# A change to a kernel

A Trainium2 kernel in raw Bass. Each change is traced through the code before it is run; then its result is given, and at the end why.

## The inputs

The reference program's inputs, by name, type and shape:

~~~text
x: float32 [128, 64, 256]
adj: float32 [64, 64]
L0_gnn_W1: float32 [512, 256]
L0_gnn_b1: float32 [512]
L0_gnn_g1: float32 [512]
L0_gnn_be1: float32 [512]
L0_gnn_W2: float32 [256, 512]
L0_gnn_b2: float32 [256]
L0_gnn_g2: float32 [256]
L0_gnn_be2: float32 [256]
L1_gnn_Wc: float32 [256, 256]
L1_gnn_bc: float32 [256]
L1_gnn_g1: float32 [256]
L1_gnn_be1: float32 [256]
L1_gnn_Wq: float32 [256, 256]
L1_gnn_Wk: float32 [256, 256]
L1_gnn_Wv: float32 [256, 256]
L1_gnn_Wo: float32 [256, 256]
L1_gnn_bo: float32 [256]
L1_gnn_g2: float32 [256]
L1_gnn_be2: float32 [256]
L1_gnn_W1: float32 [256, 512]
L1_gnn_b1: float32 [512]
L1_gnn_W2: float32 [512, 256]
L1_gnn_b2: float32 [256]
L1_gnn_g3: float32 [256]
L1_gnn_be3: float32 [256]
L2_gnn_Wg0: float32 [256, 256]
L2_gnn_bg0: float32 [256]
L2_gnn_Wg1: float32 [256, 256]
L2_gnn_bg1: float32 [256]
L2_gnn_Wih: float32 [4, 1024, 256]
L2_gnn_Whh: float32 [4, 1024, 256]
L2_gnn_bih: float32 [4, 1024]
L2_gnn_bhh: float32 [4, 1024]
L3_gnn_W: float32 [256, 256]
L3_gnn_a: float32 [512, 1]
~~~

## The kernel

This version passes the check below. Parts that the changes do not touch are left out, as marked.

~~~python
from contextlib import ExitStack
import concourse.bass as bass
from concourse import mybir
F32 = mybir.dt.float32
F16 = mybir.dt.float16
ALU = mybir.AluOpType
ACT = mybir.ActivationFunctionType
AX = mybir.AxisListType
P = 128
BATCH, NODES, DIM = 128, 64, 256
HID = 2 * DIM
HEADS = 4
HEAD_DIM = DIM // HEADS
GATES = 4 * DIM
SKIPS = 4
KT = DIM // P
HT = HID // P
TILE = 512
BLK = TILE // P
TILE_BATCHES = TILE // NODES
TILES = BATCH * NODES // TILE
STREAMS = 2
ROUNDS = TILES // STREAMS
BANKS = 4
EPS = 1e-5
WSCALE = 256.0
UNSCALE = 1.0 / WSCALE
SQUARES = 4
SQUARINGS = SQUARES * (ROUNDS - 1)
MASK_L1, MASK_OFF, MASK_L3 = 1.0e9, 2.0e9, 1.0e30
# ... lines 31 to 35 left out
UNIT = 1408
STAGES = 2
# ... lines 38 to 49 left out
ROWS = ["bc", "g1", "be1", "bo", "g2", "be2", "b2", "g3", "be3", "bg0", "bg1"]
# ... lines 51 to 57 left out
PARTS = 2
# ... lines 59 to 83 left out
def parts(n):
    steps = rounds(n)
    part = -(-len(steps) // PARTS)
# ... lines 87 to 92 left out
HALVES = 2
HALF = BLK // HALVES
HTOK = TILE // HALVES
GATE_I, GATE_F, GATE_G, GATE_O = range(4)
# ... lines 97 to 102 left out
    p, step, first = CELLS[c]
# ... lines 104 to 120 left out
def build(nc, x, adj, adj_t, wpack, w3t, cols, rows, out):
    ctx = ExitStack()
    with ctx:
        def sb(name, shape, dt=F32):
            return ctx.enter_context(nc.sbuf_tensor(name, shape, dt))
        def sem(name):
            return ctx.enter_context(nc.semaphore(name))
# ... lines 128 to 132 left out
        row = sb("row", [P, len(ROWS), DIM])
        ident = sb("ident", [P, P])
        a_bd = sb("a_bd", [P, P])
        at_bd = sb("at_bd", [P, P])
        gcn_t = sb("gcn_t", [P, P])
        cheb_t = sb("cheb_t", [P, P])
        mask1 = sb("mask1", [P, P])
        mask3 = sb("mask3", [P, P])
        lstm_b = sb("lstm_b", [P, SKIPS * GATES // P])
        wa1 = sb("wa1", [P, 2, KT], F16)
        wa2 = sb("wa2", [P, 2, KT, P], F16)
        bn1 = sb("bn1", [P, 2, HT])
        bn2 = sb("bn2", [P, 2, KT])
        small = sb("small", [P, 64])
        setup = sb("setup", [P, 32])
        act_in = [sb(f"act_in_{s}", [P, KT, TILE]) for s in range(STREAMS)]
        xa = [sb(f"xa_{s}", [P, BLK, DIM]) for s in range(STREAMS)]
        t = [sb(f"t_{s}", [P, BLK, DIM]) for s in range(STREAMS)]
        x1 = [sb(f"x1_{s}", [P, BLK, DIM]) for s in range(STREAMS)]
        xb = [sb(f"xb_{s}", [P, BLK, DIM]) for s in range(STREAMS)]
        hl_a = [sb(f"hl_a_{s}", [P, 2, KT, TILE], F16) for s in range(STREAMS)]
        hl_b = [sb(f"hl_b_{s}", [P, 2, KT, TILE], F16) for s in range(STREAMS)]
        pool_mem = [sb(f"pool_mem_{s}", [P, 5 * KT * TILE]) for s in range(STREAMS)]
# ... lines 156 to 162 left out
        sums = sb("sums", [P, HALF * P], F16)
        gbias = sb("gbias", [P, 2, DIM], F16)
        ones_row = sb("ones_row", [P, P], F16)
        abias = sb("abias", [P, 2, DIM], F16)
# ... lines 167 to 169 left out
        bnst1 = sb("bnst1", [P, HT, TILES, 6])
        bnst2 = sb("bnst2", [P, KT, TILES, 6])
        ps = [ctx.enter_context(nc.psum_tensor(f"ps_{s}", [P, BANKS, 512], F32)) for s in range(STREAMS)]
        h_dram = nc.dram_tensor("h_scratch", [TILES, P, HT, TILE], F32, kind="Internal").ap()
        o_dram = nc.dram_tensor("o_scratch", [TILES, P, KT, TILE], F32, kind="Internal").ap()
        x_tiles = x.rearrange("(r s b2 b) n d -> r s (b n) b2 d", r=ROUNDS, s=STREAMS, b=P // NODES)
        out_tiles = out.rearrange("(r s b2 b) n d -> r s (b n) b2 d", r=ROUNDS, s=STREAMS, b=P // NODES)
        h_tiles = h_dram.rearrange("(r s) p m n -> r s p m n", s=STREAMS)
        o_tiles = o_dram.rearrange("(r s) p m n -> r s p m n", s=STREAMS)
# ... lines 179 to 182 left out
        def vec(name, m):
            return col[:, C_AT[name][0] + m:C_AT[name][0] + m + 1]
        def vecs(name):
            a, n = C_AT[name]
            return col[:, a:a + n]
# ... lines 188 to 202 left out
        h_in = [sems(f"h_in_{i}") for i in range(2)]
        x3_in = sems("x3_in")
        used = []
        with ExitStack() as pctx:
            def psem(name):
                used.append(pctx.enter_context(nc.semaphore(name)))
                return used[-1]
            def psems(name):
                return [psem(f"{name}_{s}") for s in range(STREAMS)]
            zeroed = psem("zeroed")
            adj_in = psem("adj_in")
            vec_in = psem("vec_in")
            row_in = psem("row_in")
            w_in = [psem(f"w_in_{b}") for b in range(STAGES)]
            unit_hi = psem("unit_hi")
            unit_lo = psem("unit_lo")
# ... lines 219 to 230 stand in the diff
            hid = [pool_mem[s][:, 0:HT * TILE].rearrange("p (m n) -> p m n", m=HT) for s in range(STREAMS)]
            stage = [pool_mem[b][:, HT * TILE:HT * TILE + UNIT] for b in range(STAGES)]
            first_hid = [pool_mem[s][:, HT * TILE:2 * HT * TILE].rearrange("p (m n) -> p m n", m=HT)
                         for s in range(STREAMS)]
            w3t_sb = t[0]
            ones = x1[0][:, 0, 0:P]
            scaled = x1[0][:, 1, 0:P]
            sym = x1[0][0:NODES, 2, 0:NODES]
# ... lines 239 to 244 stand in the diff
            rsum, csum, diag, deg, dinv = (setup[:, 8 + j:9 + j] for j in range(5))
            lam_r, lam_c = setup[:, 13:14], setup[:, 14:15]
# ... lines 247 to 255 stand in the diff
            def _(sp):
                sp.wait_ge(zeroed, 2)
                for b in range(2):
# ... lines 259 to 301 stand in the diff
                nc.gpsimd.memset(at_bd[:, :], 0.0).then_inc(zeroed, 1)
                nc.gpsimd.memset(ident[:, :], 0.0).then_inc(ident_ok, 1)
                nc.gpsimd.memset(ones, 1.0).then_inc(ident_ok, 1)
                nc.gpsimd.memset(nhalf[:, :], -0.5).then_inc(ident_ok, 1)
                nc.gpsimd.memset(zero[:, :], 0.0).then_inc(ident_ok, 1)
                pool.wait_ge(ident_ok, 4)
                nc.gpsimd.memset(sums[:, :], 0.0)
                nc.gpsimd.memset(gbias[:, :, :], 0.0)
                nc.gpsimd.memset(abias[:, :, :], 0.0)
                nc.gpsimd.memset(ones_row[:, :], 1.0)
                nc.gpsimd.affine_select(out=ident[:, :], in_=ident[:, :], compare_op=ALU.not_equal, fill=1.0, base=0,
# ... lines 313 to 324 stand in the diff
                def unit_high(r, b):
                    act.wait_ge(w_in[b], r * 16 + 16)
                    nc.scalar.activation(w_hi[:, bass.ds(r * (STAGES * UNIT) + b * UNIT, UNIT)], stage[b], ACT.Copy,
                                         scale=WSCALE).then_inc(unit_hi, 1)
                def agg_high(s, n):
                    act.wait_ge(agg_ps[s], n)
                    nc.scalar.copy(hl_a[s][:, 0, :, :], by_feature(s, 0)).then_inc(agg_hi[s], 1)
                def hid_bias(s, n):
                    act.wait_ge(hid_stored[s], n * 16 - 15)
                    act.wait_ge(hid_stats[s], n)
                    for m in range(HT):
# ... lines 336 to 343 stand in the diff
                    for s in range(STREAMS):
                        unit_high(r + 1, s)
                        hid_bias(s, r + 1)
                for s in range(STREAMS):
                    agg_high(s, ROUNDS)
                for s in range(STREAMS):
                    hid_bias(s, ROUNDS)
            @block.tensor
            def _(pe):
                pe.wait_ge(step, 6)
# ... lines 354 to 371 stand in the diff
                    pe.wait_ge(hid_out[s], n * HT - HT + 1)
                    for f in range(KT):
                        for b in range(BLK):
                            mm = nc.tensor.matmul(ps[s][:, f, b * P:(b + 1) * P], xa[s][:, b, f * P:(f + 1) * P],
                                                  gcn_t[:, :], start=True, stop=True)
                    mm.then_inc(agg_ps[s], 1)
                def hidden(s, n, ms):
                    agg = hl_a[s]
                    for m in ms:
                        if m == 0:
                            pe.wait_ge(agg_lo[s], n)
                        if hid_bank[s][m] in hid_bank[s][:m]:
                            pe.wait_ge(hid_out[s], n * HT - HT + 2)
                        for k in range(KT):
                            mm = product(ps[s][:, hid_bank[s][m], :], weight("l0_w1", k, m * P, P),
                                         (agg[:, 0, k, :], agg[:, 1, k, :]), k == 0, k == KT - 1)
                        mm.then_inc(hid_ps[s], 1)
                pe.wait_ge(step, 7)
                with pe.Fori(0, ROUNDS - 1) as r:
# ... lines 391 to 411 stand in the diff
                    nc.vector.scalar_tensor_tensor(w_lo[:, part], stage[b], WSCALE, w_hi[:, part], ALU.mult,
                                                   ALU.subtract).then_inc(unit_lo, 1)
                dve.wait_ge(adj_in, 64)
                dve.wait_ge(ident_ok, 5)
                nc.vector.reduce_sum(rsum, a_bd[:, :], axis=AX.X).then_inc(step, 1)
                nc.vector.reduce_sum(csum, at_bd[:, :], axis=AX.X).then_inc(step, 1)
                nc.vector.tensor_tensor_reduce(junk_full, a_bd[:, :], ident[:, :], 1.0, 0.0, ALU.mult, ALU.add,
                                               diag).then_inc(step, 1)
                dve.wait_ge(step, 3)
                nc.vector.scalar_tensor_tensor(deg, rsum, 1.0, csum, ALU.add, ALU.add).then_inc(step, 1)
                dve.wait_ge(step, 4)
                nc.vector.tensor_tensor(deg, deg, diag, ALU.subtract).then_inc(step, 1)
                dve.wait_ge(pow_ok, 1)
                nc.vector.tensor_tensor(junk_full, a_bd[:, :], ident[:, :], ALU.add).then_inc(sq_ready, 1)
                dve.wait_ge(sq_ready, 1)
# ... lines 427 to 482 stand in the diff
                        .then_inc(agg_lo[s], 1)
                def hid_stat(s, r, ms):
                    for m in ms:
                        dve.wait_ge(hid_out[s], r * HT + m + 2)
                        st = nc.vector.bn_stats(bnst1[:, m, bass.ds(r * STREAMS + s, 1), :]
                                                .rearrange("p o c -> p (o c)"), hid[s][:, m, :])
                    if HT - 1 in ms:
                        st.then_inc(hid_stats[s], 1)
                with dve.Fori(0, ROUNDS - 1) as r:
# ... lines 492 to 565 stand in the diff
                for done in used:
                    sp.sem_clear(done)
                def store(s, n):
# ... lines 569 to 578 stand in the diff
                            sp.wait_ge(rel_lo[s], (r * 2 + i - 1) * HT)
                            sp.dma_start(hid[i][s], h_tiles[bass.ds(r * 2 + i, 1), s].rearrange("o p m n -> (o p) m n"))\
# ... lines 581 to 591 stand in the diff
                    act.wait_ge(h_in[i][s], r * 16 + 16)
                    nc.scalar.activation(hid[i][s][:, 0, :], hid[i][s][:, 0, :], ACT.Identity, bias=bn1[:, 1, 0:1],
                                         scale=bn1[:, 0, 0:1]).then_inc(aff_act[s], 1)
# ... lines 595 to 603 left out
                def out_bias(s, n):
                    act.wait_ge(o_ps[s], n + 1)
                    act.wait_ge(o_stored[s], n * 16 - 15)
                    act.wait_ge(o_stats[s], n)
                    for m in range(KT):
                        nc.scalar.activation(act_in[s][:, m, :], ps[s][:, m, :], ACT.Identity, bias=vec("b2", m),
                                             scale=UNSCALE).then_inc(o_out[s], 1)
                for s in range(STREAMS):
                    nc.scalar.activation(small[:, 40 + s:41 + s], ident[:, 0:1], ACT.Copy).then_inc(o_out[s], 1)
# ... lines 613 to 632 left out
                    high(s, ROUNDS // 2 - 1, 1)
                    out_bias(s, ROUNDS - 1)
                for s in range(STREAMS):
# ... lines 636 to 642 stand in the diff
            def _(dve):
                for s in range(STREAMS):
                    nc.vector.memset(small[:, 42 + s:43 + s], 0.0).then_inc(o_stats[s], 1)
                    nc.vector.memset(small[:, 44 + s:45 + s], 0.0).then_inc(o_stored[s], 1)
                    nc.vector.memset(small[:, 46 + s:47 + s], 0.0).then_inc(o_ps[s], 1)
                def affine(s, r, i):
                    dve.wait_ge(h_in[i][s], r * 16 + 16)
                    for m in range(1, HT):
                        nc.vector.tensor_scalar(hid[i][s][:, m, :], hid[i][s][:, m, :], bn1[:, 0, m:m + 1],
                                                bn1[:, 1, m:m + 1], ALU.mult, ALU.add).then_inc(aff_dve[s], 1)
# ... lines 653 to 658 left out
                def out_stat(s, r):
                    for m in range(KT):
                        dve.wait_ge(o_out[s], r * KT + m + 2)
                        st = nc.vector.bn_stats(bnst2[:, m, bass.ds(r * STREAMS + s, 1), :]
                                                .rearrange("p o c -> p (o c)"), act_in[s][:, m, :])
                    st.then_inc(o_stats[s], 1)
# ... lines 665 to 669 left out
                with dve.Fori(0, ROUNDS // 2 - 1) as r:
# ... lines 671 to 675 left out
                    out_stat(1, r * 2)
                    affine(1, r + 1, 0)
                    low(0, r + 1, 0)
                    out_stat(0, r * 2 + 1)
                    affine(0, r + 1, 1)
                    low(1, r + 1, 0)
                    out_stat(1, r * 2 + 1)
                affine(1, ROUNDS // 2 - 1, 1)
# ... lines 684 to 704 stand in the diff
                def second(s, n):
                    pe.wait_ge(o_out[s], n * KT - KT + 1)
                    for k in range(HT):
                        pe.wait_ge(rel_lo[s], n * HT - (HT - 1 - k))
                        half = hl[s][k // KT]
                        for m in range(KT):
                            mm = product(ps[s][:, m, :], weight("l0_w2", k, m * P, P),
                                         (half[:, 0, k % KT, :], half[:, 1, k % KT, :]), k == 0, k == HT - 1)
# ... lines 713 to 716 left out
        with ExitStack() as pctx:
            def psems(name):
                return [pctx.enter_context(nc.semaphore(f"{name}_{s}")) for s in range(STREAMS)]
            class Signal:
                def __init__(self, name, order, ahead=0):
                    self.order = order.split()
                    self.ahead = ahead
                    self.sems = [[pctx.enter_context(nc.semaphore(f"{name}_{h}_{s}")) for h in range(HALVES)]
# ... lines 725 to 727 left out
                def at(self, s, n, h, which):
                    each = len(self.order)
                    return self.sems[s][h], n * each + self.ahead * each - (each - 1 - self.order.index(which))
                def before(self, s, n, h, which):
                    each = len(self.order)
                    return self.sems[s][h], n * each - (each - 1 - self.order.index(which))
            x_in = x3_in
            o_in, out_stored, y_ok = psems("o_in"), psems("out_stored"), psems("y_ok")
# ... lines 736 to 805 left out
            part = [[m[:, h * 2560:(h + 1) * 2560] for h in range(HALVES)] for m in mem]
# ... lines 807 to 833 left out
            def step_of(name):
                base, _, h = name.partition(".")
                return base, int(h or 0)
# ... lines 837 to 869 stand in the diff
            def _(pe):
                def turn_back(s, n, h, src, bank, which):
                    for b in range(HALF):
                        at_b = (h * HALF + b) * P
                        for f in range(KT):
                            mm = nc.tensor.transpose(tok(s, bank)[:, b, f * P:(f + 1) * P], src[:, f, at_b:at_b + P],
                                                     ident[:, :])
# ... lines 877 to 1080 left out
                with pe.Fori(1, ROUNDS) as r:
                    for some in parts(r):
                        with pe.Fori(0, 1):
                            for name, s, n in some:
                                run(name, s, n)
                for name, s, n in closing():
                    run(name, s, n)
# ... lines 1088 to 1094 stand in the diff
                def ln_apply(s, n, h):
                    act.wait_ge(*ln_out.at(s, n, h, "l3.nmr"))
                    for b in range(h * HALF, (h + 1) * HALF):
                        op = nc.scalar.activation(xb[s][:, b, :], t[s][:, b, :], ACT.Identity, bias=nmr[s][:, b:b + 1],
                                                  scale=rstd[s][:, b:b + 1])
                    op.then_inc(gat_ok.of(s, h), 1)
                def high(s, n, h, which):
                    src = fea(s, FEAT_BANK[which][h])
                    act.wait_ge(*feat_ps.at(s, n, h, which))
# ... lines 1104 to 1251 left out
            @block.vector
            def _(dve):
                for s in range(STREAMS):
                    for h in range(HALVES):
# ... lines 1256 to 1261 stand in the diff
                    nc.vector.memset(hold[:, held[0]:held[0] + 1], 0.0)
                    held[0] += 1
                def ln(s, n, h, j, last):
                    last.then_inc(ln_step.of(s, h), 1)
                    dve.wait_ge(*ln_step.at(s, n, h, f"{j}.t"))
                    for b in range(h * HALF, (h + 1) * HALF):
                        op = nc.vector.bn_stats(stats[s][:, b, :], t[s][:, b, :])
# ... lines 1269 to 1299 left out
                def add_y(s, n, h):
                    dve.wait_ge(x_in[s], n * 16)
# ... lines 1302 to 1305 left out
                def low(s, n, h, which):
                    dve.wait_ge(*feat_hi.at(s, n, h, which))
# ... lines 1308 to 1524 left out
~~~

## The check

Each version is built for the chip and then run in the instruction-level simulator with its race detector on. The run must end, and the outputs must be finite and agree with the reference within bounds. A version can fail by a data race, a semaphore race, a deadlock, NaN or inf, wrong values, a read of memory that it has not written, or a refusal by the build. The simulator fills memory that was never written with NaN and refuses most reads of bytes that still belong to an earlier tile. The race detector takes semaphore waits and drains, with what follows from them, as order. Queue order serves between TensorE's matmuls and transposes, except in the row-tile case below; on another engine it does not order a compute instruction's write after an earlier compute instruction's read, whatever the distance. It also counts as data races, when nothing orders them, two engines on one PSUM bank and 32-partition quadrant, reads included; two matmuls from different row tiles of one tiling mode into one bank and quadrant; and two Pool instructions in which different Q7 cores both read or both write the same 16 partitions, the cores being counted from each operand's start partition. A wait on an engine's compute instruction covers its earlier compute instructions. Most reads of SBUF or PSUM bytes last written under another tensor's name are refused, padding included.

## Change 1, to the kernel above

~~~diff
--- before.py
+++ after.py
@@ -219,12 +219,13 @@
             ident_ok = psem("ident_ok")
             step = psem("step")
             rows_ok = psem("rows_ok")
+            inv_ok = psem("inv_ok")
+            begun = psem("square_begun")
+            set_ok = psem("set_ok")
             pow_ok = psem("pow_ok")
             gcn_ps = psem("gcn_ps")
             sq_ps = psem("sq_ps")
             sq_ready = psem("sq_ready")
-            lam_ps = psem("lam_ps")
-            wa_ps = psem("wa_ps")
             x_in, agg_ps, agg_hi, agg_lo, hid_ps, hid_out, hid_stats, hid_stored = (
                 psems(n) for n in ("p1_x_in", "agg_ps", "agg_hi", "agg_lo", "hid_ps", "hid_out", "hid_stats", "hid_stored"))
             bn_step, bn_pow = psem("bn1_step"), psem("bn1_pow")
@@ -239,6 +240,7 @@
             powr = x1[0][0:NODES, 3, 0:NODES]
             junk = x1[1][0:NODES, 0, 0:NODES]
             junk_full = x1[1][:, 1, 0:P]
+            scaled_row = xb[1][:, :, :]
             tr_part = setup[0:NODES, 0:1]
             inv_tr = setup[0:NODES, 1:2]
             lam_part = setup[0:NODES, 2:4]
@@ -247,9 +249,8 @@
             lam_v = setup[:, 16:18]
             wa_f = setup[:, 20:20 + 2 * KT]
             spare = ps[1][:, BANKS - 1, :]
-            SUMS = spare[:, 2 * P:3 * P]
-            SQ, TR, LAM, WA, GCN = (spare[0:NODES, 0:NODES], spare[:, 64:65], spare[:, 66:68], spare[:, 72:72 + 2 * KT],
-                                    spare[:, P:2 * P])
+            SQ, TR, LAM, WA = spare[0:NODES, 0:NODES], spare[:, 64:65], spare[:, 66:68], spare[:, 72:72 + 2 * KT]
+            GCN, SUMS = (ps[0][:, BANKS - 1, j * P:(j + 1) * P] for j in range(2))
             hid_bank = [[2, 3, 0, 1], [2, 0, 1, 2]]
             block = pctx.enter_context(nc.Block())
             @block.sync
@@ -259,43 +260,42 @@
                     d = slice(b * NODES, (b + 1) * NODES)
                     sp.dma_start(a_bd[d, d], adj).then_inc(adj_in, 16)
                     sp.dma_start(at_bd[d, d], adj_t).then_inc(adj_in, 16)
+                for s in range(STREAMS):
+                    sp.dma_start(xa[s][:, :, :], x_tiles[1, s]).then_inc(x_in[s], 16)
+                sp.dma_start(stage[0], wpack[:, 0:UNIT]).then_inc(w_in[0], 16)
                 sp.dma_start(col[:, :], cols).then_inc(vec_in, 16)
+                sp.dma_start(stage[1], wpack[:, UNIT:2 * UNIT]).then_inc(w_in[1], 16)
                 sp.dma_start(w3t_sb[:, 0:KT, :], w3t).then_inc(vec_in, 16)
-                sp.dma_start(stage[0], wpack[:, 0:UNIT]).then_inc(w_in[0], 16)
-                for s in range(STREAMS):
-                    sp.dma_start(xa[s][:, :, :], x_tiles[0, s]).then_inc(x_in[s], 16)
-                sp.dma_start(stage[1], wpack[:, UNIT:2 * UNIT]).then_inc(w_in[1], 16)
                 sp.dma_start(row[:, :, :], rows.partition_broadcast(P)).then_inc(row_in, 16)
                 def store(s, n):
                     sp.wait_ge(hid_out[s], n * HT + 1)
-                    sp.dma_start(h_tiles[bass.ds(n - 1, 1), s].rearrange("o p m n -> (o p) m n"), hid[s])\
+                    sp.dma_start(h_tiles[bass.ds(n, 1), s].rearrange("o p m n -> (o p) m n"), hid[s])\
                         .then_inc(hid_stored[s], 16)
                 def load_unit(r, b):
                     sp.wait_ge(unit_lo, r * STAGES + b - (STAGES - 1))
                     sp.dma_start(stage[b], wpack[:, bass.ds(r * (STAGES * UNIT) + b * UNIT, UNIT)]).then_inc(w_in[b], 16)
-                def load_x(s, r):
+                def load_x(s, r, tile):
                     sp.wait_ge(agg_ps[s], r)
-                    sp.dma_start(xa[s][:, :, :], x_tiles[bass.ds(r, 1), s].rearrange("o p b d -> (o p) b d"))\
+                    sp.dma_start(xa[s][:, :, :], x_tiles[bass.ds(tile, 1), s].rearrange("o p b d -> (o p) b d"))\
                         .then_inc(x_in[s], 16)
                 for b in range(STAGES):
                     load_unit(1, b)
                 with sp.Fori(1, ROUNDS - 1) as r:
                     for s in range(STREAMS):
-                        load_x(s, r)
+                        load_x(s, r, r + 1)
                     for s in range(STREAMS):
                         load_unit(r + 1, s)
                         store(s, r)
                 for s in range(STREAMS):
-                    load_x(s, ROUNDS - 1)
-                for n in (ROUNDS - 1, ROUNDS):
-                    for s in range(STREAMS):
-                        store(s, n)
+                    load_x(s, ROUNDS - 1, 0)
+                for s in range(STREAMS):
+                    store(s, ROUNDS - 1)
                 for s in range(STREAMS):
                     sp.wait_ge(unit_lo, UNITS)
                     sp.wait_ge(hid_stored[s], 17)
-                    sp.dma_start(first_hid[s], h_tiles[0, s]).then_inc(h_in[0][s], 16)
-                for s in range(STREAMS):
-                    sp.wait_ge(hid_stored[s], 16 * ROUNDS + 1)
+                    sp.dma_start(first_hid[s], h_tiles[1, s]).then_inc(h_in[1][s], 16)
+                for s in range(STREAMS):
+                    sp.wait_ge(hid_stored[s], 16 * (ROUNDS - 1) + 1)
             @block.gpsimd
             def _(pool):
                 nc.gpsimd.memset(a_bd[:, :], 0.0).then_inc(zeroed, 1)
@@ -313,12 +313,46 @@
                                         pattern=[[-1, P]], channel_multiplier=1).then_inc(ident_ok, 1)
                 pool.wait_ge(step, 5)
                 nc.gpsimd.tensor_tensor(dinv, deg, nhalf[:, 0:1], ALU.pow).then_inc(pow_ok, 1)
-                pool.wait_ge(bn_step, HT + 1)
+                pool.wait_ge(adj_in, 64)
+                nc.gpsimd.tensor_scalar(mask1[:, :], a_bd[:, :], 0.0, MASK_L1, ALU.is_le, ALU.mult).then_inc(set_ok, 1)
+                nc.gpsimd.tensor_scalar(mask3[:, :], a_bd[:, :], 0.0, MASK_L3, ALU.is_equal, ALU.mult).then_inc(set_ok, 1)
+                pool.wait_ge(set_ok, 2)
+                nc.gpsimd.memset(mask1[0:NODES, NODES:P], MASK_OFF).then_inc(set_ok, 1)
+                pool.wait_ge(set_ok, 3)
+                nc.gpsimd.memset(mask1[NODES:P, 0:NODES], MASK_OFF).then_inc(set_ok, 1)
+                pool.wait_ge(set_ok, 4)
+                pool.wait_ge(vec_in, 32)
+                nc.gpsimd.tensor_tensor(lstm_b[:, :], vecs("bih"), vecs("bhh"), ALU.add).then_inc(set_ok, 1)
+                pool.wait_ge(set_ok, 5)
+                for g in (GATE_I, GATE_F, GATE_O):
+                    part = lstm_b[:, :].rearrange("p (w g k) -> p w g k", g=4, k=KT)[:, :, g, :]
+                    half = nc.gpsimd.tensor_scalar(part, part, 0.5, None, ALU.mult)
+                half.then_inc(set_ok, 1)
+                pool.wait_ge(set_ok, 6)
+                pool.wait_ge(row_in, 16)
+                g0 = ROWS.index("bg0")
+                for j, name in enumerate(("bo", "b2")):
+                    nc.gpsimd.tensor_scalar(scaled_row[:, j, :], row[:, ROWS.index(name), :], WSCALE, None, ALU.mult)
+                nc.gpsimd.tensor_scalar(scaled_row[:, 2:4, :], row[:, g0:g0 + 2, :], WSCALE, None, ALU.mult).then_inc(set_ok, 1)
+                pool.wait_ge(set_ok, 7)
+                done = 7
+                for p in (0, 32, 64):
+                    one = slice(p, p + 1)
+                    nc.gpsimd.tensor_copy(abias[one, :, :], scaled_row[one, 0:2, :]) if p < 64 else None
+                    nc.gpsimd.tensor_copy(gbias[one, :, :], scaled_row[one, 2:4, :]).then_inc(set_ok, 1)
+                    done += 1
+                    pool.wait_ge(set_ok, done)
+                one = slice(32, 33)
+                nc.gpsimd.tensor_tensor(abias[one, :, :], scaled_row[one, 0:2, :], abias[one, :, :], ALU.subtract)                    .then_inc(set_ok, 1)
+                pool.wait_ge(set_ok, done + 1)
+                one = slice(64, 65)
+                nc.gpsimd.tensor_tensor(gbias[one, :, :], scaled_row[one, 2:4, :], gbias[one, :, :], ALU.subtract)                    .then_inc(set_ok, 1)
+                pool.wait_ge(set_ok, done + 2)
+                pool.wait_ge(bn_step, 2 * HT + 1)
                 nc.gpsimd.tensor_tensor(small[:, 24:24 + HT], small[:, 16:16 + HT], nhalf[:, 0:HT], ALU.pow)\
                     .then_inc(bn_pow, 1)
             @block.scalar
             def _(act):
-                act.wait_ge(vec_in, 32)
                 act.wait_ge(ident_ok, 5)
                 for s in range(STREAMS):
                     nc.scalar.activation(small[:, 40 + s:41 + s], ident[:, 0:1], ACT.Copy).then_inc(hid_out[s], 1)
@@ -336,8 +370,15 @@
                         act.wait_ge(hid_ps[s], n * HT - (HT - 1 - m))
                         nc.scalar.activation(hid[s][:, m, :], ps[s][:, hid_bank[s][m], :], ACT.Identity,
                                              bias=vec("b1", m), scale=UNSCALE).then_inc(hid_out[s], 1)
-                for b in range(STAGES):
-                    unit_high(0, b)
+                unit_high(0, 0)
+                act.wait_ge(step, 7)
+                for j in range(HALF):
+                    part = slice(j * P, (j + 1) * P)
+                    nc.scalar.copy(sums[0:1, part], SUMS[0:1, :])
+                    nc.scalar.copy(sums[64:65, part], SUMS[64:65, :])
+                    nc.scalar.copy(sums[32:33, part], SUMS[32:33, :]).then_inc(rows_ok, 1)
+                unit_high(0, 1)
+                act.wait_ge(vec_in, 32)
                 with act.Fori(0, ROUNDS - 1) as r:
                     for s in range(STREAMS):
                         agg_high(s, r + 1)
@@ -354,18 +395,11 @@
                 pe.wait_ge(ident_ok, 5)
                 nc.tensor.transpose(GCN, scaled, ident[:, :])
                 nc.tensor.matmul(SUMS, ones, at_bd[:, :], start=True, stop=True).then_inc(gcn_ps, 1)
-                pe.wait_ge(vec_in, 32)
-                pe.wait_ge(unit_lo, 1)
-                for half in range(2):
-                    for kt in range(KT):
-                        for ot in range(KT):
-                            mm = nc.tensor.matmul(WA[:, half * KT + kt:half * KT + kt + 1],
-                                                  w3t_sb[:, ot, kt * P:(kt + 1) * P],
-                                                  vec("a", half * KT + ot), start=(ot == 0), stop=(ot == KT - 1))
-                mm.then_inc(wa_ps, 1)
-                def square(k):
-                    pe.wait_ge(sq_ready, k * 2 + 2)
-                    nc.tensor.matmul(TR, ones[0:NODES, :], tr_part, start=True, stop=True)
+                def square(j, which):
+                    pe.wait_ge(sq_ready, j * 3 + 2 + which)
+                    pe.sem_inc(begun, 1)
+                    if which == 0:
+                        nc.tensor.matmul(TR, ones[0:NODES, :], tr_part, start=True, stop=True)
                     nc.tensor.matmul(SQ, powr, powr, start=True, stop=True).then_inc(sq_ps, 1)
                 def aggregate(s, n):
                     pe.wait_ge(x_in[s], n * 16)
@@ -391,21 +425,28 @@
                     for s in range(STREAMS):
                         aggregate(s, r + 1)
                     for s in range(STREAMS):
-                        square(r * SQUARES + 2 * s)
                         hidden(s, r + 1, range(HT // 2))
-                        square(r * SQUARES + 2 * s + 1)
+                        square(r * STREAMS + s, 0)
                         hidden(s, r + 1, range(HT // 2, HT))
+                        square(r * STREAMS + s, 1)
                 for s in range(STREAMS):
                     aggregate(s, ROUNDS)
                 hidden(0, ROUNDS, range(HT))
-                pe.wait_ge(sq_ready, 2 * SQUARINGS + 3)
-                nc.tensor.matmul(LAM, ones[0:NODES, :], lam_part, start=True, stop=True).then_inc(lam_ps, 1)
+                pe.wait_ge(vec_in, 32)
+                pe.wait_ge(sq_ready, 3 * (SQUARINGS // 2) + 3)
+                nc.tensor.matmul(LAM, ones[0:NODES, :], lam_part, start=True, stop=True)
+                for half in range(2):
+                    for kt in range(KT):
+                        for ot in range(KT):
+                            nc.tensor.matmul(WA[:, half * KT + kt:half * KT + kt + 1], w3t_sb[:, ot, kt * P:(kt + 1) * P],
+                                             vec("a", half * KT + ot), start=(ot == 0), stop=(ot == KT - 1))
                 hidden(1, ROUNDS, range(HT))
             @block.vector
             def _(dve):
                 for s in range(STREAMS):
                     nc.vector.memset(small[:, 42 + s:43 + s], 0.0).then_inc(hid_stats[s], 1)
                     nc.vector.memset(small[:, 44 + s:45 + s], 0.0).then_inc(hid_stored[s], 1)
+                    nc.vector.memset(small[:, 46 + s:47 + s], 0.0).then_inc(h_in[0][s], 16)
                 def unit_low(r, b):
                     part = bass.ds(r * (STAGES * UNIT) + b * UNIT, UNIT)
                     dve.wait_ge(unit_hi, r * STAGES + b + 1)
@@ -427,56 +468,31 @@
                 nc.vector.tensor_scalar(scaled, junk_full, dinv, None, ALU.mult).then_inc(step, 1)
                 dve.wait_ge(gcn_ps, 1)
                 nc.vector.tensor_scalar(gcn_t[:, :], GCN, dinv, None, ALU.mult).then_inc(step, 1)
-                for j in range(HALF):
-                    part = slice(j * P, (j + 1) * P)
-                    nc.vector.tensor_copy(sums[0:1, part], SUMS[0:1, :])
-                    nc.vector.tensor_copy(sums[64:65, part], SUMS[64:65, :])
-                    nc.vector.tensor_copy(sums[32:33, part], SUMS[32:33, :]).then_inc(rows_ok, 1)
+                unit_low(0, 0)
+                nc.vector.tensor_tensor(sym, a_bd[0:NODES, 0:NODES], at_bd[0:NODES, 0:NODES], ALU.add).then_inc(step, 1)
+                dve.wait_ge(step, 8)
+                nc.vector.tensor_scalar(sym, sym, 0.5, None, ALU.mult).then_inc(step, 1)
+                dve.wait_ge(step, 9)
+                nc.vector.tensor_copy(powr, sym).then_inc(step, 1)
+                dve.wait_ge(step, 10)
+                nc.vector.tensor_tensor_reduce(junk, powr, powr, 1.0, 0.0, ALU.mult, ALU.add, tr_part)\
+                    .then_inc(sq_ready, 1)
                 for j in range(HALF):
                     part = slice(j * P, (j + 1) * P)
                     dve.wait_ge(rows_ok, j + 1)
-                    nc.vector.tensor_tensor(sums[32:33, part], SUMS[32:33, :], sums[32:33, part], ALU.subtract)\
-                        .then_inc(rows_ok, 1)
-                for b in range(STAGES):
-                    unit_low(0, b)
-                nc.vector.tensor_scalar(mask1[:, :], a_bd[:, :], 0.0, MASK_L1, ALU.is_le, ALU.mult).then_inc(step, 1)
-                nc.vector.tensor_scalar(mask3[:, :], a_bd[:, :], 0.0, MASK_L3, ALU.is_equal, ALU.mult).then_inc(step, 1)
-                dve.wait_ge(step, 9)
-                nc.vector.memset(mask1[0:NODES, NODES:P], MASK_OFF).then_inc(step, 1)
-                nc.vector.memset(mask1[NODES:P, 0:NODES], MASK_OFF).then_inc(step, 1)
-                dve.wait_ge(vec_in, 32)
-                nc.vector.tensor_tensor(lstm_b[:, :], vecs("bih"), vecs("bhh"), ALU.add).then_inc(step, 1)
-                dve.wait_ge(step, 12)
-                for g in (GATE_I, GATE_F, GATE_O):
-                    part = lstm_b[:, :].rearrange("p (w g k) -> p w g k", g=4, k=KT)[:, :, g, :]
-                    half = nc.vector.tensor_scalar(part, part, 0.5, None, ALU.mult)
-                half.then_inc(step, 1)
-                dve.wait_ge(wa_ps, 1)
-                nc.vector.tensor_scalar(wa_f, WA, WSCALE, None, ALU.mult).then_inc(step, 1)
-                dve.wait_ge(step, 14)
-                nc.vector.tensor_copy(wa1[:, 0, :], wa_f[:, 0:KT]).then_inc(step, 1)
-                nc.vector.tensor_copy(wa2[:, 0, :, :], wa_f[:, KT:2 * KT].unsqueeze(2).broadcast_to([P, KT, P]))\
-                    .then_inc(step, 1)
-                dve.wait_ge(step, 16)
-                nc.vector.tensor_tensor(wa1[:, 1, :], wa_f[:, 0:KT], wa1[:, 0, :], ALU.subtract).then_inc(step, 1)
-                nc.vector.tensor_tensor(wa2[:, 1, :, :], wa_f[:, KT:2 * KT].unsqueeze(2).broadcast_to([P, KT, P]),
-                                        wa2[:, 0, :, :], ALU.subtract).then_inc(step, 1)
-                nc.vector.tensor_tensor(sym, a_bd[0:NODES, 0:NODES], at_bd[0:NODES, 0:NODES], ALU.add).then_inc(step, 1)
-                dve.wait_ge(step, 19)
-                nc.vector.tensor_scalar(sym, sym, 0.5, None, ALU.mult).then_inc(step, 1)
-                dve.wait_ge(step, 20)
-                nc.vector.tensor_copy(powr, sym).then_inc(step, 1)
-                dve.wait_ge(step, 21)
-                nc.vector.tensor_tensor_reduce(junk, powr, powr, 1.0, 0.0, ALU.mult, ALU.add, tr_part)\
-                    .then_inc(sq_ready, 1)
-                def square(k):
-                    dve.wait_ge(sq_ps, k + 1)
-                    nc.vector.reciprocal(inv_tr, TR[0:NODES, :]).then_inc(step, 1)
-                    dve.wait_ge(step, k + 22)
-                    nc.vector.tensor_scalar(powr, SQ, inv_tr, None, ALU.mult).then_inc(sq_ready, 1)
-                    dve.wait_ge(sq_ready, k * 2 + 3)
-                    nc.vector.tensor_tensor_reduce(junk, powr, powr, 1.0, 0.0, ALU.mult, ALU.add, tr_part)\
-                        .then_inc(sq_ready, 1)
+                    nc.vector.tensor_tensor(sums[32:33, part], SUMS[32:33, :], sums[32:33, part], ALU.subtract)
+                unit_low(0, 1)
+                def square(j, which):
+                    dve.wait_ge(sq_ps, j * 2 + which + 1)
+                    if which == 0:
+                        nc.vector.reciprocal(inv_tr, TR[0:NODES, :]).then_inc(inv_ok, 1)
+                        dve.wait_ge(inv_ok, j + 1)
+                        nc.vector.tensor_scalar(powr, SQ, inv_tr, None, ALU.mult).then_inc(sq_ready, 1)
+                    else:
+                        nc.vector.tensor_copy(powr, SQ).then_inc(sq_ready, 1)
+                        dve.wait_ge(sq_ready, j * 3 + 4)
+                        nc.vector.tensor_tensor_reduce(junk, powr, powr, 1.0, 0.0, ALU.mult, ALU.add, tr_part)\
+                            .then_inc(sq_ready, 1)
                 def agg_low(s, n):
                     dve.wait_ge(agg_hi[s], n)
                     nc.vector.tensor_tensor(hl_a[s][:, 1, :, :], by_feature(s, 0), hl_a[s][:, 0, :, :], ALU.subtract)\
@@ -492,74 +508,45 @@
                     for s in range(STREAMS):
                         agg_low(s, r + 1)
                     for s in range(STREAMS):
-                        square(r * SQUARES + 2 * s)
                         unit_low(r + 1, s)
                         hid_stat(s, r, range(HT // 2))
-                        square(r * SQUARES + 2 * s + 1)
+                        square(r * STREAMS + s, 0)
                         hid_stat(s, r, range(HT // 2, HT))
+                        square(r * STREAMS + s, 1)
                 for s in range(STREAMS):
                     agg_low(s, ROUNDS)
-                dve.wait_ge(row_in, 16)
-                g0 = ROWS.index("bg0")
-                for p in (0, 32, 64):
-                    one = slice(p, p + 1)
-                    nc.vector.tensor_scalar(gbias[one, :, :], row[one, g0:g0 + 2, :], WSCALE, None, ALU.mult)\
-                        .then_inc(rows_ok, 1)
-                dve.wait_ge(rows_ok, HALVES * HALF + 3)
-                for j, name in enumerate(("bo", "b2")):
-                    nc.vector.tensor_scalar(abias[0:1, j, :], row[0:1, ROWS.index(name), :], WSCALE, None, ALU.mult)
-                    nc.vector.tensor_scalar(abias[32:33, j, :], row[32:33, ROWS.index(name), :], WSCALE, None, ALU.mult)\
-                        .then_inc(rows_ok, 1)
-                one = slice(32, 33)
-                for j, name in enumerate(("bo", "b2")):
-                    dve.wait_ge(rows_ok, HALVES * HALF + 4 + j)
-                    nc.vector.scalar_tensor_tensor(abias[one, j, :], row[one, ROWS.index(name), :], WSCALE, abias[one, j, :],
-                                                   ALU.mult, ALU.subtract).then_inc(rows_ok, 1)
-                one = slice(64, 65)
-                nc.vector.scalar_tensor_tensor(gbias[one, :, :], row[one, g0:g0 + 2, :], WSCALE, gbias[one, :, :], ALU.mult,
-                                               ALU.subtract).then_inc(rows_ok, 1)
-                dve.wait_ge(sq_ready, 2 * SQUARINGS + 2)
+                dve.wait_ge(sq_ready, 3 * (SQUARINGS // 2) + 2)
                 nc.vector.tensor_tensor_reduce(junk, sym, powr, 1.0, 0.0, ALU.mult, ALU.add, lam_part[:, 0:1])\
                     .then_inc(pow_ok, 1)
                 dve.wait_ge(pow_ok, 2)
                 nc.vector.tensor_tensor_reduce(junk, ident[0:NODES, 0:NODES], powr, 1.0, 0.0, ALU.mult, ALU.add,
                                                lam_part[:, 1:2]).then_inc(sq_ready, 1)
                 hid_stat(0, ROUNDS - 1, range(HT))
-                dve.wait_ge(lam_ps, 1)
-                nc.vector.tensor_copy(lam_v, LAM).then_inc(pow_ok, 1)
-                dve.wait_ge(pow_ok, 3)
-                nc.vector.reciprocal(lam_r, lam_v[:, 1:2]).then_inc(pow_ok, 1)
-                dve.wait_ge(pow_ok, 4)
-                nc.vector.tensor_scalar(lam_c, lam_v[:, 0:1], lam_r, 1e-8, ALU.mult, ALU.add).then_inc(pow_ok, 1)
-                dve.wait_ge(pow_ok, 5)
-                nc.vector.reciprocal(lam_r, lam_c).then_inc(pow_ok, 1)
-                dve.wait_ge(pow_ok, 6)
-                nc.vector.tensor_scalar(lam_c, lam_r, 2.0, None, ALU.mult).then_inc(pow_ok, 1)
-                dve.wait_ge(pow_ok, 7)
-                nc.vector.scalar_tensor_tensor(cheb_t[:, :], at_bd[:, :], lam_c, ident[:, :], ALU.mult, ALU.subtract)\
-                    .then_inc(pow_ok, 1)
-                hid_stat(1, ROUNDS - 1, range(HT))
-                for s in range(STREAMS):
-                    dve.wait_ge(hid_stats[s], ROUNDS + 1)
+                dve.wait_ge(hid_stats[0], ROUNDS + 1)
+                dve.wait_ge(hid_stats[1], ROUNDS)
                 for m in range(HT):
+                    dve.wait_ge(hid_out[1], (ROUNDS - 1) * HT + m + 2)
+                    nc.vector.bn_stats(bnst1[:, m, TILES - 1, :], hid[1][:, m, :]).then_inc(bn_step, 1)
+                    dve.wait_ge(bn_step, 2 * m + 1)
                     nc.vector.bn_aggr(small[:, 2 * m:2 * m + 2], bnst1[:, m, :, :].rearrange("p t c -> p (t c)"))\
                         .then_inc(bn_step, 1)
                 m_v = small[:, 0:2 * HT].rearrange("p (m c) -> p m c", c=2)
-                dve.wait_ge(bn_step, HT)
+                dve.wait_ge(bn_step, 2 * HT)
                 nc.vector.tensor_scalar(small[:, 16:16 + HT], m_v[:, :, 1], EPS, None, ALU.add).then_inc(bn_step, 1)
                 dve.wait_ge(bn_pow, 1)
                 nc.vector.tensor_tensor(bn1[:, 0, :], vecs("g1"), small[:, 24:24 + HT], ALU.mult).then_inc(bn_step, 1)
-                dve.wait_ge(bn_step, HT + 2)
+                dve.wait_ge(bn_step, 2 * HT + 2)
                 nc.vector.tensor_tensor(small[:, 32:32 + HT], m_v[:, :, 0], bn1[:, 0, :], ALU.mult).then_inc(bn_step, 1)
-                dve.wait_ge(bn_step, HT + 3)
+                dve.wait_ge(bn_step, 2 * HT + 3)
                 nc.vector.tensor_tensor(bn1[:, 1, :], vecs("be1"), small[:, 32:32 + HT], ALU.subtract).then_inc(bn_step, 1)
         with ExitStack() as pctx:
             aff_act, aff_dve, rel_hi, rel_lo, o_ps, o_out, o_stats, o_stored = (
                 sems(n) for n in ("aff_act", "aff_dve", "rel_hi", "rel_lo", "o_ps", "o_out", "o_stats", "o_stored"))
-            hid = [first_hid, [pool_mem[s][:, 0:HT * TILE].rearrange("p (m n) -> p m n", m=HT) for s in range(STREAMS)]]
+            hid = [hid, first_hid]
             hl = [[hl_a[s], hl_b[s]] for s in range(STREAMS)]
             bn_step = sem("bn2_step")
             bn_pow = sem("bn2_pow")
+            set2_ok = sem("set2_ok")
             block = pctx.enter_context(nc.Block())
             @block.sync
             def _(sp):
@@ -569,10 +556,6 @@
                     sp.wait_ge(o_out[s], n * KT + 1)
                     sp.dma_start(o_tiles[bass.ds(n - 1, 1), s].rearrange("o p m n -> (o p) m n"), act_in[s][:, :, :])\
                         .then_inc(o_stored[s], 16)
-                for s in range(STREAMS):
-                    sp.dma_start(hid[1][s], h_tiles[1, s]).then_inc(h_in[1][s], 16)
-                for s in range(STREAMS):
-                    sp.dma_start(xa[s][:, :, :], x_tiles[0, s]).then_inc(x3_in[s], 16)
                 with sp.Fori(1, ROUNDS // 2) as r:
                     for i in range(2):
                         for s in range(STREAMS):
@@ -581,11 +564,12 @@
                                 .then_inc(h_in[i][s], 16)
                         for s in range(STREAMS):
                             store(s, r * 2 + i - 1)
-                for i in range(2):
-                    for s in range(STREAMS):
-                        store(s, ROUNDS - 1 + i)
-                for s in range(STREAMS):
-                    sp.wait_ge(o_stored[s], 16 * ROUNDS + 1)
+                for s in range(STREAMS):
+                    sp.dma_start(xa[s][:, :, :], x_tiles[ROUNDS - 1, s]).then_inc(x3_in[s], 16)
+                for s in range(STREAMS):
+                    store(s, ROUNDS - 1)
+                for s in range(STREAMS):
+                    sp.wait_ge(o_stored[s], 16 * (ROUNDS - 1) + 1)
             @block.scalar
             def _(act):
                 def affine(s, r, i):
@@ -636,7 +620,7 @@
                     out_bias(s, ROUNDS)
             @block.gpsimd
             def _(pool):
-                pool.wait_ge(bn_step, KT + 1)
+                pool.wait_ge(bn_step, 2 * KT + 1)
                 nc.gpsimd.tensor_tensor(small[:, 24:24 + KT], small[:, 16:16 + KT], nhalf[:, 0:KT], ALU.pow)\
                     .then_inc(bn_pow, 1)
             @block.vector
@@ -684,21 +668,41 @@
                 for s in range(STREAMS):
                     low(s, ROUNDS // 2 - 1, 1)
                     out_stat(s, ROUNDS - 2)
-                for s in range(STREAMS):
-                    out_stat(s, ROUNDS - 1)
-                for s in range(STREAMS):
-                    dve.wait_ge(o_stats[s], ROUNDS + 1)
+                out_stat(0, ROUNDS - 1)
+                nc.vector.tensor_copy(lam_v, LAM).then_inc(set2_ok, 1)
+                nc.vector.tensor_scalar(wa_f, WA, WSCALE, None, ALU.mult).then_inc(set2_ok, 1)
+                dve.wait_ge(set2_ok, 2)
+                nc.vector.reciprocal(lam_r, lam_v[:, 1:2]).then_inc(set2_ok, 1)
+                nc.vector.tensor_copy(wa1[:, 0, :], wa_f[:, 0:KT])
+                nc.vector.tensor_copy(wa2[:, 0, :, :], wa_f[:, KT:2 * KT].unsqueeze(2).broadcast_to([P, KT, P]))\
+                    .then_inc(set2_ok, 1)
+                dve.wait_ge(set2_ok, 4)
+                nc.vector.tensor_scalar(lam_c, lam_v[:, 0:1], lam_r, 1e-8, ALU.mult, ALU.add).then_inc(set2_ok, 1)
+                nc.vector.tensor_tensor(wa1[:, 1, :], wa_f[:, 0:KT], wa1[:, 0, :], ALU.subtract)
+                nc.vector.tensor_tensor(wa2[:, 1, :, :], wa_f[:, KT:2 * KT].unsqueeze(2).broadcast_to([P, KT, P]),
+                                        wa2[:, 0, :, :], ALU.subtract)
+                dve.wait_ge(set2_ok, 5)
+                nc.vector.reciprocal(lam_r, lam_c).then_inc(set2_ok, 1)
+                dve.wait_ge(set2_ok, 6)
+                nc.vector.tensor_scalar(lam_c, lam_r, 2.0, None, ALU.mult).then_inc(set2_ok, 1)
+                dve.wait_ge(set2_ok, 7)
+                nc.vector.scalar_tensor_tensor(cheb_t[:, :], at_bd[:, :], lam_c, ident[:, :], ALU.mult, ALU.subtract)
+                dve.wait_ge(o_stats[0], ROUNDS + 1)
+                dve.wait_ge(o_stats[1], ROUNDS)
                 for m in range(KT):
+                    dve.wait_ge(o_out[1], (ROUNDS - 1) * KT + m + 2)
+                    nc.vector.bn_stats(bnst2[:, m, TILES - 1, :], act_in[1][:, m, :]).then_inc(bn_step, 1)
+                    dve.wait_ge(bn_step, 2 * m + 1)
                     nc.vector.bn_aggr(small[:, 2 * m:2 * m + 2], bnst2[:, m, :, :].rearrange("p t c -> p (t c)"))\
                         .then_inc(bn_step, 1)
                 m_v = small[:, 0:2 * KT].rearrange("p (m c) -> p m c", c=2)
-                dve.wait_ge(bn_step, KT)
+                dve.wait_ge(bn_step, 2 * KT)
                 nc.vector.tensor_scalar(small[:, 16:16 + KT], m_v[:, :, 1], EPS, None, ALU.add).then_inc(bn_step, 1)
                 dve.wait_ge(bn_pow, 1)
                 nc.vector.tensor_tensor(bn2[:, 0, :], vecs("g2"), small[:, 24:24 + KT], ALU.mult).then_inc(bn_step, 1)
-                dve.wait_ge(bn_step, KT + 2)
+                dve.wait_ge(bn_step, 2 * KT + 2)
                 nc.vector.tensor_tensor(small[:, 32:32 + KT], m_v[:, :, 0], bn2[:, 0, :], ALU.mult).then_inc(bn_step, 1)
-                dve.wait_ge(bn_step, KT + 3)
+                dve.wait_ge(bn_step, 2 * KT + 3)
                 nc.vector.tensor_tensor(bn2[:, 1, :], vecs("be2"), small[:, 32:32 + KT], ALU.subtract).then_inc(bn_step, 1)
             @block.tensor
             def _(pe):
@@ -837,33 +841,35 @@
             block = pctx.enter_context(nc.Block())
             @block.sync
             def _(sp):
-                def load_o(s, r):
-                    sp.dma_start(act_in[s][:, :, :], o_tiles[bass.ds(r, 1), s].rearrange("o p m n -> (o p) m n"))\
+                def load_o(s, tile):
+                    sp.dma_start(act_in[s][:, :, :], o_tiles[bass.ds(tile, 1), s].rearrange("o p m n -> (o p) m n"))\
                         .then_inc(o_in[s], 16)
-                def load_x(s, r):
-                    sp.dma_start(xa[s][:, :, :], x_tiles[bass.ds(r, 1), s].rearrange("o p b d -> (o p) b d"))\
+                def load_x(s, tile):
+                    sp.dma_start(xa[s][:, :, :], x_tiles[bass.ds(tile, 1), s].rearrange("o p b d -> (o p) b d"))\
                         .then_inc(x_in[s], 16)
-                def store(s, n):
+                def store(s, n, tile):
                     for h in range(HALVES):
                         sp.wait_ge(*gat_ok.at(s, n, h, "out"))
-                    sp.dma_start(out_tiles[bass.ds(n - 1, 1), s].rearrange("o p b d -> (o p) b d"), xb[s][:, :, :])\
+                    sp.dma_start(out_tiles[bass.ds(tile, 1), s].rearrange("o p b d -> (o p) b d"), xb[s][:, :, :])\
                         .then_inc(out_stored[s], 16)
                 def load_next(s, n):
                     for h in range(HALVES):
                         sp.wait_ge(*tok_ps.at(s, n, h, "y"))
-                    load_o(s, n)
+                    load_o(s, n - 1)
                     for h in range(HALVES):
                         sp.wait_ge(*ln_step.at(s, n, h, "l1.t"))
-                    load_x(s, n)
-                for s in range(STREAMS):
-                    load_o(s, 0)
-                with sp.Fori(1, ROUNDS) as n:
+                    load_x(s, n - 1)
+                for s in range(STREAMS):
+                    load_next(s, 1)
+                for s in range(STREAMS):
+                    store(s, 1, ROUNDS - 1)
+                with sp.Fori(2, ROUNDS) as n:
                     for s in range(STREAMS):
                         load_next(s, n)
                     for s in range(STREAMS):
-                        store(s, n)
-                for s in range(STREAMS):
-                    store(s, ROUNDS)
+                        store(s, n, n - 2)
+                for s in range(STREAMS):
+                    store(s, ROUNDS, ROUNDS - 2)
                 for s in range(STREAMS):
                     sp.wait_ge(out_stored[s], 16 * ROUNDS + 1)
             @block.tensor
@@ -1088,7 +1094,7 @@
             @block.scalar
             def _(act):
                 def norm_y(s, n):
-                    act.wait_ge(o_in[s], n * 16)
+                    act.wait_ge(o_in[s], n * 16 - 15)
                     for m in range(KT):
                         nc.scalar.activation(act_in[s][:, m, :], act_in[s][:, m, :], ACT.Identity,
                                              bias=bn2[:, 1, m:m + 1], scale=bn2[:, 0, m:m + 1]).then_inc(y_ok[s], 1)
@@ -1256,6 +1262,7 @@
                         nc.vector.memset(small[:, 40 + 2 * s + h:41 + 2 * s + h], 0.0).then_inc(banks_free.of(s, h), 1)
                         nc.vector.memset(small[:, 48 + 2 * s + h:49 + 2 * s + h], 0.0).then_inc(gat_ok.of(s, h), len(gat_ok.order))
                     nc.vector.memset(small[:, 44 + s:45 + s], 0.0).then_inc(out_stored[s], 1)
+                    nc.vector.memset(small[:, 52 + s:53 + s], 0.0).then_inc(o_in[s], 1)
                 held = [0]
                 def wait_apart(semaphore, value):
                     dve.wait_ge(semaphore, value)
~~~

### Trace

1. The hunks, in order.
- Semaphores: `inv_ok`, `begun`, `set_ok` added; `lam_ps`, `wa_ps` removed.
- `scaled_row = xb[1]`, [128, 4, 256] fp32.
- `GCN`, `SUMS` move to `ps[0]` bank 3; `SQ, TR, LAM, WA` stay in `ps[1]` bank 3.
- SP, phase 1: tiles run in order 1..7, 0; stores go to `h_tiles[n]`; the last round is not stored; `first_hid` loads tile 1 on `h_in[1]`.
- Pool: takes `mask1`, `mask3`, `lstm_b`, `abias`, `gbias`, chained on `set_ok`.
- ACT: takes the `SUMS` copies after `step >= 7`.
- PE: new `square(j, which)` with `pe.sem_inc(begun, 1)`; `WA` moves beside `LAM`.
- DVE: pre-increments `h_in[0]` by 16; new setup order; merged `bn_stats`/`bn_aggr`.
- Phase 2: `hid = [hid, first_hid]`; `LAM`/`WA` read here under `set2_ok`; last store dropped.
- Phase 3: tile order 7, 0..6; `o_in` pre-incremented by 1.

Constants: ROUNDS = 8, HT = 4, KT = 2, HALF = 2, SQUARINGS = 28.

2. `GCN`/`SUMS` bank at setup. PE writes both and increments `gcn_ps` on the second; the Trainium skill, "PSUM — Partial Sum Buffer", states that matmuls complete in program order. DVE reads `GCN` after `gcn_ps >= 1`, giving `step` = 7. ACT waits `step >= 7`, reads `SUMS` on quadrants 0, 2, 1, and raises `rows_ok` to 1 (j=0), then 2 (j=1).

3. DVE subtract against the ACT copies. DVE at j=0 runs `dve.wait_ge(rows_ok, 1)`, then `tensor_tensor(sums[32:33, part], SUMS[32:33, :], ...)`, a read of `ps[0]` bank 3, quadrant 1. That wait covers only ACT's j=0 copies. ACT's j=1 `nc.scalar.copy(sums[32:33, part], SUMS[32:33, :])` reads the same bank and quadrant. Does ACT wait on DVE before it? No wait stands between ACT's j=0 and j=1. Does DVE already know of ACT's j=1 copy through another wait? Before the subtract DVE waits on `unit_hi >= 1` (from `unit_high(0, 0)`, which precedes the copies), `step`, `gcn_ps`, and no later ACT signal. `unit_low(0, 1)` would cover it but comes after the loop. Two engines read one bank and quadrant with no order; the check counts this, reads included, and the same skill page records ScalarE-read with VectorE-read as a collision. Earlier both reads were on DVE. This pair is unordered on every schedule.

4. The same bank against PE. `hid_bank[0] = [2, 3, 0, 1]`, so `hidden(0, 1, range(2))` writes `ps[0]` bank 3 at m=1. It waits `agg_lo[0] >= 1`. `agg_low` stands on DVE after both subtracts, and `agg_hi` on ACT after the copies; a wait on an engine's compute instruction covers its earlier compute instructions. Both readers are ordered before the overwrite.

5. `zeroed` memset of `sums` on Pool precedes the `affine_select` that brings `ident_ok` to 5, and `act.wait_ge(ident_ok, 5)` remains. `vec_in` is waited before the loop that uses `vec("b1", m)`. `unit_high(0, 0)` waits `w_in[0] >= 16`. Ordered.

6. `sq_ready` counts. Setup gives 1 (`junk_full`), then 2 (`tr_part`). PE `square(0,0)` waits 2; DVE writes `powr`: 3; PE `square(0,1)` waits 3; DVE copy: 4, waits 0·3+4, reduce: 5; PE `square(1,0)` waits 5. At j=13: waits 41, 42; ends at 44 = 3·14+2, which DVE waits. The second `lam_part` reduce gives 45 = 3·14+3, PE's wait. `sq_ps` waits 1, 2, ... 28 match. `inv_ok` j+1 matches. The write of `powr` follows `sq_ps`, which covers PE's read. `begun` is never waited on, only cleared in phase 2; whether a sequencer increment is ordered with that clear depends on the block boundary. Open, and later than step 3.

7. Deadlock from the moved squares? PE: `hidden(s, m 0..1)`, `square 0`, `hidden(m 2..3)`, `square 1`. DVE: `unit_low`, `hid_stat(0..1)`, `square 0`, `hid_stat(2..3)`, `square 1`. `hid_stat(0..1)` needs ACT's `hid_out` for m 0, 1, needing PE's first half, issued before `square 0`. `hid_stat(2..3)` needs PE's second half, which follows PE's `square 0`, needing only the previous DVE square. For s=1, m=3 reuses bank 2 and waits `hid_out >= 2` at n=1, met by ACT m=0. No cycle appears.

8. Pool chain. `set_ok`: masks 2, memsets 3, 4, `lstm_b` 5, halves 6, `scaled_row` 7, copies 8–10, subtracts 11, 12; waits match. The three `tensor_scalar` on `lstm_b` and three on `scaled_row` are unsynchronised but start at partition 0, so each core keeps its own partitions. At p=0 and p=32, the `abias` and `gbias` copies both start at the same partition; across p a wait stands. `memset(mask1[NODES:P, ...])` uses shifted cores but follows `set_ok >= 3` and precedes `set_ok >= 4`. The `ident_ok`-unwaited memsets of `gbias`: `set_ok` waits cover earlier Pool instructions. The `a_bd` read by Pool (SBUF) beside DVE's is read-read. `scaled_row` is written wholly, rows 0..3, before reads. All operands are SBUF; engine legality of `is_le` with `mult` on Pool the Trainium skill does not say.

9. `WA` beside `LAM`. Each column's two matmuls are consecutive, start on ot=0; clearing written-bits leaves earlier data. `LAM` follows `sq_ready >= 45`, after DVE's last `SQ` read. Phase 2 reads `ps[1]` bank 3 on DVE; printed `second` writes banks 0..1 only; other bank uses are left out. `w3t_sb = t[0]` stays loaded.

10. Phase 1 stores. `store(s, r)` writes `h_tiles[r]` for round r = tile r, r=1..7; round 8 is tile 0, left in `hid`. Final wait 16·7+1 = 113. `h_in[0]` = 16 from the memset meets `affine(s, 0, 0)`; `h_in[1]` = 16 from the load of tile 1 after `hid_stored >= 17`. `bn_step`: per m, stats 2m+1, aggr 2m+2; 8, then 9 for Pool, 10, 11. The `bnst1` slot 15 is written by the new `bn_stats` after `hid_out[1] >= 30+m`. Consistent.

11. Phases 2 and 3. `o_tiles[0..6]` stored; tile 7 stays in `act_in`, `xa` gets `x_tiles[7]`. `norm_y` waits 1 at n=1, 17 at n=2. `load_next(s, n)` loads tile n−1 for round n+1: tiles 0..6. Stores: round 1 to 7, round n to n−2, round 8 to 6. `lam_r` rewrite follows `set2_ok >= 5`, covering its read. Counts agree.

12. Weighing. The unordered ACT/DVE reads of `ps[0]` bank 3, quadrant 1 (step 3) arise in setup on every schedule, before the open `begun` question and anything in later phases. A Pool operand refusal at build remains possible but unsupported. The forecast is a data race, as a PSUM bank conflict.

Verdict before the run: it fails with a data race (chance of passing: 6 in 100).

### Result

The version failed with a data race.

~~~text
PsumBankConflict: PSUM bank conflict (core 0): DVE READ(ps_0) and the earlier Activation READ(ps_0) both use PSUM bank 3, partitions 32-63, and nothing orders them: the earlier instruction is Activation instruction #9 and engine DVE is only synchronized with Activation instructions through #6.
Prior Instruction I-202 : ACT TensorCopy out=[dt.float16@sums_set+8320:[[256, 1], [1, 128]]] in=[dt.float32@ps_0_set+67200:[[2048, 1], [1, 128]]]  update:S[rows_ok]++1
Current Instruction I-533 : DVE TensorTensor wait:S[rows_ok]>=1 out=[dt.float16@sums_set+8192:[[256, 1], [1, 128]]] in=[dt.float32@ps_0_set+67200:[[2048, 1], [1, 128]], dt.float16@sums_set+8192:[[256, 1], [1, 128]]] op=AluOpType.subtract 
~~~

## Trying a fix

Step 3 found this fault. I-533 is the DVE subtract for j=0, waiting `rows_ok>=1`; I-202 is the j=1 ACT copy, #9. DVE knows ACT only through #6, so bank 3 on partitions 32-63 is shared unordered. Both subtracts must wait for all `HALF` copies.

~~~diff
--- before.py
+++ after.py
@@ -480,5 +480,5 @@
                 for j in range(HALF):
                     part = slice(j * P, (j + 1) * P)
-                    dve.wait_ge(rows_ok, j + 1)
+                    dve.wait_ge(rows_ok, HALF)
                     nc.vector.tensor_tensor(sums[32:33, part], SUMS[32:33, :], sums[32:33, part], ALU.subtract)
                 unit_low(0, 1)
~~~

`HALF` is 2, and ACT raises `rows_ok` to 2 at its last copy, so that wait covers #9 before either subtract. ACT reaches it after `unit_hi` 1 and `step` 7, neither of which needs a subtract, so no cycle forms. `agg_lo[0]` still orders both readers before PE overwrites the bank. The remaining risk is a fault hidden until now: the `begun` increment and its clear, Pool operand legality, or a left-out line. These weigh less than the plain ordering argument. Chance of passing: 83 in 100.

The patched version passed the check.

The pass confirms that ordering both `SUMS` subtracts after ACT's last copy removes the reported conflict, and the check found no other fault; the patched version was not run on a chip. It cures the fault and gives up only the overlap of DVE's first subtract with ACT's second trip. "all `HALF` copies" is loose in number: `HALF` = 2 trips make six copies. The j=1 subtract already waited for 2, so the patch changes only the wait of the j=0 subtract. One wait before the loop would serve as well.

## Why change 1 failed

The check decides it: two engines on one PSUM bank and quadrant need order, reads included. The Trainium skill, "PSUM — Partial Sum Buffer", agrees: overlapping ScalarE and VectorE reads there raise `PSUM_COLLISION` and mostly return wrong data, so a chip is exposed whenever the two overlap (not run). Before the change every read of `SUMS` stood on DVE, so no two engines read it.

The trace in hindsight. Step 3 decided it, and the run named its pair. In step 5, "`zeroed` memset of `sums`" is false, since `nc.gpsimd.memset(sums[:, :], 0.0)` increments no semaphore; the order through `ident_ok` at 5 that the step gives still holds. Step 6 (`begun`) left a question to the block boundary, and step 9 (other bank uses) one to lines not printed; the patched version keeps both and passed, so the check accepts them. The Pool legality doubt of step 8 is settled: the build accepted the kernel. No second fault showed.

To carry over. When some reads of a PSUM region move to another engine, check the two engines by bank and 32-partition quadrant, reads against reads included. A per-trip wait orders the consumer only after that trip, so the producer's later trips into the same bank and quadrant need an order too: the consumer waits for them as well, or they wait for the consumer's read.
